# A change to a kernel

A Trainium2 kernel in raw Bass. Each change is traced through the code before it is run; then its result is given, and at the end why.

## The inputs

From the reference program:

~~~python
kernel_name = 'mk_sandwich_d1_jaxref_r4_ad9cb4'
~~~

The reference program's inputs, by name, type and shape:

~~~text
L0_attn_x: float32 [8, 1024, 256]
L0_attn_W_DQ: float32 [256, 64]
L0_attn_W_UQ: float32 [64, 256]
L0_attn_W_QR: float32 [64, 128]
L0_attn_W_DKV: float32 [256, 64]
L0_attn_W_UK: float32 [64, 256]
L0_attn_W_UV: float32 [64, 256]
L0_attn_W_KR: float32 [256, 8]
L0_attn_W_O: float32 [256, 256]
L0_ffn_integration_weight: float32 [256]
L0_ffn_mu: float32 [256]
L0_ffn_router_w1: float32 [256, 64]
L0_ffn_router_b1: float32 [64]
L0_ffn_router_w2: float32 [64, 8]
L0_ffn_router_b2: float32 [8]
L0_ffn_halt_w1: float32 [256, 64]
L0_ffn_halt_b1: float32 [64]
L0_ffn_halt_w2: float32 [64, 1]
L0_ffn_halt_b2: float32 [1]
L0_ffn_expert_w1: float32 [8, 512, 64]
L0_ffn_expert_b1: float32 [8, 64]
L0_ffn_expert_w2: float32 [8, 64, 768]
L0_ffn_expert_b2: float32 [8, 768]
L0_ffn_shared_w1: float32 [512, 64]
L0_ffn_shared_b1: float32 [64]
L0_ffn_shared_w2: float32 [64, 768]
L0_ffn_shared_b2: float32 [768]
L0_ffn_shared_weight: float32 []
L0_ffn_refine_w1: float32 [256, 512]
L0_ffn_refine_b1: float32 [512]
L0_ffn_refine_w2: float32 [512, 256]
L0_ffn_refine_b2: float32 [256]
~~~

## The kernel

This version passes the check below. Parts that the changes do not touch are left out, as marked.

~~~python
from contextlib import ExitStack
import numpy as np
import concourse.bass as bass
from concourse import mybir
F32 = mybir.dt.float32
# ... lines 6 to 11 stand in the diff
BATCH, SEQ, D = 8, 1024, 256
TOKENS = BATCH * SEQ
TILES = SEQ // P
HEADS, HEAD, ROPE_DIM = 16, 16, 8
# ... lines 16 to 19 left out
QK_UP = 16.0
PV_LAG = 3
PROB_SETS = 4
BLOCK = 512
BT = BLOCK // P
EXPERTS, HIDDEN = 8, 64
MC = EXPERTS * HIDDEN // P
HALF_STEP = 0.05
def attention(nc, x_dram, consts_dram, w_dram, x1_dram):
# ... lines 29 to 35 left out
    BLOCKS = 3
# ... lines 37 to 55 left out
        for t, (kind, half, i) in PROJECTION.items():
            job_at[(b - 1) * STEPS + t] = (kind, b, half, i)
        for t, (kind, half, i) in OUTPUT.items():
# ... lines 59 to 66 left out
    with ExitStack() as ctx:
        def sb(name, shape, dt=F32):
            return ctx.enter_context(nc.sbuf_tensor(name, shape, dt))
        def sem(name):
            return ctx.enter_context(nc.semaphore(name))
        psum = ctx.enter_context(nc.psum_tensor("psum_a", [P, 8, 512], F32))
        ACC_BANK, WORK_BANK = 4, 6
# ... lines 74 to 116 left out
        raw = probs[:].rearrange("p s u n -> p (s u n)")
# ... lines 118 to 158 left out
        def _(sp):
# ... lines 160 to 208 left out
            for w in range(-1, BATCH + 1):
# ... lines 210 to 216 left out
                if after + 1 < BATCH:
                    sp.wait_ge(job_done, number[("XT", after, 1, 1)] + 1)
# ... lines 219 to 228 left out
        def _(pool):
# ... lines 230 to 261 left out
            def x_scale(b):
                pool.wait_ge(x_stats_ready, b + 1)
                pool.tensor_tensor(x_rstd[:], x_veps[:], half_neg[:], ALU.pow).then_inc(x_rstd_ready, 1)
# ... lines 265 to 283 left out
        def _(act):
            def read_out(job):
# ... lines 286 to 320 left out
                act.activation(dst, src, ACT.Copy).then_inc(act_evac, 1)
            def exponentials(s, u):
# ... lines 323 to 327 left out
                act.activation(probs[:, s % PROB_SETS, 2 * u:2 * u + 2, q0:512], psum[:, 2 * u:2 * u + 2, q0:512], ACT.Exp,
                               scale=exp_scale).then_inc(exp_done, 1)
            def copy_acc(gci):
# ... lines 331 to 333 left out
                act.activation(acc_sb[:, gci % 2, :], psum[:, ACC_BANK + gci % 2, :], ACT.Copy).then_inc(acc_copied, 1)
# ... lines 335 to 345 left out
        def _(dve):
# ... lines 347 to 353 left out
            shares = ((w_latent[:, 0], w_latent[:, 1], raw_latent, 1.0), (w_kr[:, 0], w_kr[:, 1], raw_kr, 1.0),
# ... lines 355 to 434 left out
            def x_row_stats(b, tiles):
                dve.wait_ge(x_loaded, 16 * (b + 1))
                for t in tiles:
                    last = dve.bn_stats(x_stats[:, t, :], x_in[:, t, :])
                if t == TILES - 1:
                    then_wait(last)
            def x_moments(b):
                spread_of(x_stats, TILES, x_mean[:], x_veps[:]).then_inc(x_stats_ready, 1)
            def x_normalize(b, tiles):
                dve.wait_ge(x_rstd_ready, b + 1)
                for t in tiles:
                    last = dve.tensor_scalar(x_in[:, t, :], x_in[:, t, :], x_mean[:, t:t + 1], x_rstd[:, t:t + 1],
                                             ALU.subtract, ALU.mult)
                if t == TILES - 1:
                    last.then_inc(xn_ready, 1)
# ... lines 450 to 488 left out
        def _(pe):
# ... lines 490 to 504 left out
            def run(job):
                kind, b, half, i = job
                bank = psum[:, WORK_BANK + number[job] % 2, :]
# ... lines 508 to 512 left out
                if kind in ("KR", "LAT"):
                    w = w_kr if kind == "KR" else w_latent
                    out = bank[0:40] if kind == "KR" else bank
                    for k in range(2):
                        pe.wait_ge(dve_evac, dve_value[("XT", b, half, k)])
# ... lines 518 to 526 left out
                if kind == "V":
                    for n in range(2):
                        rows = slice(128 * (2 * i + n), 128 * (2 * i + n) + 128)
# ... lines 530 to 535 left out
                if kind == "OR":
                    for n in range(2):
                        rows = slice(128 * (2 * i + n), 128 * (2 * i + n) + 128)
# ... lines 539 to 587 left out
def mixture(nc, x1_dram, consts_dram, w_dram, xf_dram, row_scale):
    blk_v = x1_dram.rearrange("(i t p) d -> i p t d", p=P, t=BT)
    xf_v = xf_dram.rearrange("(i t p) d -> i p t d", p=P, t=BT)
    BLOCKS = TOKENS // BLOCK
    G3 = 3 * D
    SLOTS = 3
# ... lines 594 to 630 stand in the diff
    GELS = 3
    gel_turn = {job: n for n, job in enumerate(hidden)}
    lower_value, made = {}, 0
    for job in hidden:
        made += 2 if job[3] == EDGE else 1
        lower_value[job] = made
    shared = [job for job in jobs if job[0] == "H" and job[3] == SHARED]
    shared_turn = {job: n for n, job in enumerate(shared)}
    with ExitStack() as ctx:
        def sb(name, shape, dt=F32):
            return ctx.enter_context(nc.sbuf_tensor(name, shape, dt))
        def sem(name):
            return ctx.enter_context(nc.semaphore(name))
        psum = ctx.enter_context(nc.psum_tensor("psum_f", [P, 8, 512], F32))
# ... lines 645 to 649 left out
        w2 = sb("w2", [P, 2, FULL, G3], F32R)
        w2y = sb("w2y", [P, 2, G3], F32R)
        w2z = sb("w2z", [P, 2, G3], F32R)
        ws2 = sb("ws2", [P, 2, G3], F32R)
        halt_w2 = sb("halt_w2", [P, 1])
        halt_b2 = sb("halt_b2", [P, 1])
        wr1 = sb("wr1", [P, 2, 2, HIDDEN], F32R)
# ... lines 657 to 659 left out
        mu = sb("mu_all", [P, D])
        share = sb("share", [P, 4])
        spread_w = sb("spread_w", [P, 5, P], BF16)
# ... lines 663 to 670 stand in the diff
        ctx_t = sb("ctx_t", [P, 2, 4, BLOCK], F32R)
        gel = sb("gel", [P, GELS + 1, BLOCK])
        picked = sb("picked", [P, 2, 2, 2, 4, P], F32R)
        gates = sb("gates", [P, 2, SLOTS, 2 * D])
        soft_b = sb("soft_b", [P, 2, SLOTS, D])
        tmp = sb("tmp", [P, SLOTS, D])
        xm = sb("xm", [P, BT, D])
        router_h = sb("router_h", [HIDDEN, BLOCK])
        onehot = sb("onehot", [P, BT, P])
        alpha = sb("alpha", [P, 2, BT, SLOTS])
        coef = sb("coef", [P, 2, 2, BT, SLOTS])
        gap = sb("gap", [P, 2, BT])
        haltv = sb("haltv", [P, 2, 2, BT])
# ... lines 684 to 698 left out
        x_loaded = [sem(f"f_x_loaded{q}") for q in range(XS)]
        xm_ready = sem("f_xm_ready")
        xf_stored = [sem(f"f_xf_stored{q}") for q in range(XS)]
# ... lines 702 to 705 left out
        act_read = sem("f_act_read")
        dve_read = sem("f_dve_read")
# ... lines 708 to 713 left out
        upper_picked = sem("f_upper_picked")
        lower_picked = sem("f_lower_picked")
# ... lines 716 to 718 left out
        unit_done = sem("f_unit_done")
        def bank(job):
            return psum[:, number[job] % 3, :]
        def job_ready(eng, job):
            eng.wait_ge(job_done, number[job] + 1)
        def act_took(eng, job):
            eng.wait_ge(act_read, act_value[job])
        def dve_took(eng, job):
            eng.wait_ge(dve_read, dve_value[job])
        def bank_read(eng, job):
# ... lines 729 to 740 stand in the diff
        raw_s2u = soft_b[:, 1].rearrange("p s n -> p (s n)")
        raw_spread = gel[:].rearrange("p g n -> p (g n)")[:, 0:5 * P].rearrange("p (i n) -> p i n", i=5)
        W = w_dram
        loads = [(ident[:], consts_dram["ident"]), (lower_no[:], consts_dram["lower_no"].partition_broadcast(P))]
        for c in range(4):
            rows = slice(P * c, P * c + P)
            loads.append((raw_w1[c][:, 0:384].rearrange("p (e h) -> p e h", e=6),
                          W["expert_w1"][1:7, rows, :].rearrange("e p h -> p e h")))
            loads.append((raw_w1[c][:, 384:448], W["expert_w1"][0, rows, :]))
            loads.append((raw_w1[c][:, 448:512], W["expert_w1"][7, rows, :]))
            loads.append((raw_w1[c][:, 512:576], W["shared_w1"][rows]))
# ... lines 752 to 757 stand in the diff
            for r in (0, 64):
                loads.append((raw_e[r:r + 64, i], W["expert_w2"][e]))
            for r in ((64, 96), (0, 32))[i]:
                loads.append((raw_z[r:r + EXPERTS, i], W["expert_b2"]))
            loads.append((raw_spread[64 * i:64 * i + EXPERTS], consts_dram["spread"][i]))
# ... lines 763 to 769 stand in the diff
            (raw_s2[96:97], W["shared_b2"].unsqueeze(0)),
            (halt_w2[64:128], W["halt_w2"]),
            (halt_b2[:], W["halt_b2"].partition_broadcast(P)),
            (raw_r1, W["router_w1"].rearrange("(k p) h -> p k h", p=P)),
            (br1[:], W["router_b1"].unsqueeze(1)),
            (wr2[:], W["router_w2"]),
            (br2[:], W["router_b2"].partition_broadcast(P)),
            (mu[:], W["mu"].partition_broadcast(P)),
            (share[:, 0:1], W["shared_weight"].partition_broadcast(P)),
# ... lines 779 to 781 left out
        def _(sp):
            for k in range(XS):
                sp.dma_start(xs[:, k], blk_v[k]).then_inc(x_loaded[k], 16)
            sp.wait_ge(cleared, 1)
# ... lines 786 to 792 stand in the diff
                    sp.dma_start(xs[:, k % XS], blk_v[k + XS]).then_inc(x_loaded[k % XS], 16)
            for q in range(XS):
                sp.wait_ge(xf_stored[q], 16 * len(range(q, BLOCKS, XS)))
        @block.gpsimd
        def _(pool):
# ... lines 798 to 803 left out
            def x_scale(k):
                pool.wait_ge(stats_ready, k + 1)
                pool.tensor_tensor(rstd[:, k], veps[:], half_neg[:], ALU.pow).then_inc(rstd_ready, 1)
# ... lines 807 to 813 stand in the diff
                    pool.tensor_tensor(low[64:128, 0], g[64:128], up[64:128, 4].bitcast(F32), ALU.subtract).then_inc(lower_made, 1)
                    pool.wait_ge(lower_made, lower_value[job])
                else:
                    pool.tensor_tensor(low[:, 1 + m], g, up[:, 1 + m].bitcast(F32), ALU.subtract).then_inc(lower_made, 1)
            def pick_lower(n):
# ... lines 819 to 832 stand in the diff
                    pool.wait_ge(xn_ready, k + 1)
                if n >= 4:
                    pool.wait_ge(unit_done, n - 3)
# ... lines 836 to 876 stand in the diff
            act.activation(share[:, 1:2], share[:, 0:1], ACT.Tanh, scale=0.5).then_inc(share_tanh, 1)
            act.wait_ge(weights_ready, 1)
            def read_out(job):
                kind, k, it, i = job
                src = bank(job)
                job_ready(act, job)
                if kind == "XT":
                    act.activation(ctx_t[:, 0, i], src, ACT.Copy).then_inc(act_read, 1)
                if kind == "RT":
                    act.activation(router_h[:], src[0:HIDDEN], ACT.Gelu, bias=br1[:]).then_inc(act_read, 1)
                if kind == "LG":
                    if k > 0:
                        act.wait_ge(onehot_ready, k)
                    act.activation(lg_in[:], src[:, 0:BT * EXPERTS].rearrange("p (t e) -> p t e", t=BT), ACT.Copy).then_inc(act_read, 1)
                if kind == "HT":
# ... lines 892 to 912 stand in the diff
                        act.activation(low[64:128, 4], src[0:64], ACT.Gelu, bias=b[0:64])
                        act.activation(low[0:64, 0], src[64:128], ACT.Gelu, bias=b[64:128])
                        act.activation(up[64:128, 4], src[64:128], ACT.Gelu, bias=b[64:128]).then_inc(act_read, 1)
# ... lines 916 to 922 stand in the diff
                act.wait_ge(slot_done, SLOTS * n + s + 1)
                act.activation(gates[:, n % 2, s, first:2 * D], psum[:, AG_BANK + s, first:2 * D], ACT.Tanh,
                               scale=0.5).then_inc(gate_read, 1)
            def softplus(n, slots):
                act.wait_ge(slot_done, SLOTS * n + slots.stop)
                src = soft_psum[:, slots.start * D:slots.stop * D]
                act.activation(soft_b[:, n % 2, slots], src.rearrange("p (s n) -> p s n", n=D), ACT.Softplus).then_inc(b_read, 1)
            for item in order:
                if item[0] == "slot":
                    _, n, s = item
# ... lines 933 to 942 left out
                if item[0] == "MT":
                    k = item[1]
                    act.wait_ge(gap_ready, k + 1)
                    act.activation(gap[:, 1], gap[:, 0], ACT.Tanh, scale=0.5).then_inc(gap_tanh, 1)
        @block.vector
        def _(dve):
            dve.wait_ge(weights_in, 16 * len(loads))
            split = [0]
            def after(ins):
                split[0] += 1
                ins.then_inc(split_step, 1)
                dve.wait_ge(split_step, split[0])
# ... lines 955 to 961 stand in the diff
            after(dve.tensor_copy(w2y[:], raw_e))
            for parts, src in shares:
                dve.tensor_tensor(parts[:, 1], src, parts[:, 0].bitcast(F32), ALU.subtract)
            for i, rows, r in ((0, slice(0, 64), 96), (1, slice(64, 128), 32)):
                dve.tensor_tensor(w2z[rows, i], raw_e[rows, i], w2y[rows, i].bitcast(F32), ALU.subtract)
                last = dve.tensor_tensor(w2z[r:r + EXPERTS, i], raw_z[r:r + EXPERTS, i], w2z[r:r + EXPERTS, i].bitcast(F32), ALU.subtract)
            after(last)
            after(dve.tensor_copy(ws2[64:65, 1], ws2[64:65, 0].bitcast(F32)))
            after(dve.tensor_copy(ws2[64:128, 0], raw_s2u[64:128]))
# ... lines 971 to 989 left out
            def x_row_stats(k):
                dve.wait_ge(x_loaded[k % XS], 16 * (k // XS + 1))
                for t in range(BT):
                    last = dve.bn_stats(stats[:, t, :], xs[:, k % XS, t, :])
                then_wait(last)
                dve.tensor_tensor(moments[:, 0], stats[:, :, 1], stats[:, :, 4], ALU.add)
                dve.tensor_tensor(moments[:, 1], stats[:, :, 1], stats[:, :, 4], ALU.subtract)
                then_wait(dve.tensor_tensor(moments[:, 2], stats[:, :, 2], stats[:, :, 5], ALU.add))
                dve.tensor_scalar(mean[:, k], moments[:, 0], 0.5, None, ALU.mult)
                dve.tensor_scalar(moments[:, 2], moments[:, 2], 1.0 / D, EPS, ALU.mult, ALU.add)
                then_wait(dve.tensor_tensor(moments[:, 1], moments[:, 1], moments[:, 1], ALU.mult))
                dve.scalar_tensor_tensor(out=veps[:], in0=moments[:, 1], scalar=0.25, in1=moments[:, 2],
                                         op0=ALU.mult, op1=ALU.add).then_inc(stats_ready, 1)
            def x_normalize(k):
                dve.wait_ge(rstd_ready, k + 1)
                for t in range(BT):
                    last = dve.tensor_scalar(xs[:, k % XS, t, :], xs[:, k % XS, t, :], mean[:, k, t:t + 1], rstd[:, k, t:t + 1],
                                             ALU.subtract, ALU.mult)
                last.then_inc(xn_ready, 1)
            def x_lower(k, it, c):
                job = ("XT", k, it, c)
                act_took(dve, job)
# ... lines 1012 to 1018 stand in the diff
                other = lg[:].unsqueeze(2).to_broadcast([P, BT, EXPERTS, EXPERTS])
                own = lg[:].unsqueeze(3).to_broadcast([P, BT, EXPERTS, EXPERTS])
                before = lower_no[:].unsqueeze(1).to_broadcast([P, BT, EXPERTS, EXPERTS])
                first, second = onehot[:, :, 0:EXPERTS], onehot[:, :, 64:64 + EXPERTS]
                then_wait(dve.tensor_tensor(lg[:], lg_in[:], br2[:].unsqueeze(1).to_broadcast([P, BT, EXPERTS]), ALU.add))
                dve.tensor_tensor(above[:], other, own, ALU.is_gt)
                then_wait(dve.tensor_tensor(level[:], other, own, ALU.is_ge))
                then_wait(dve.tensor_tensor(level[:], level[:], before, ALU.mult))
                then_wait(dve.tensor_tensor(above[:], above[:], level[:], ALU.max))
                then_wait(dve.tensor_reduce(rank[:], above[:], mybir.AxisListType.X, ALU.add))
                then_wait(dve.tensor_scalar(chosen[:], rank[:], 1.5, None, ALU.is_lt))
                then_wait(dve.tensor_tensor(level[:], chosen[:].unsqueeze(2).to_broadcast([P, BT, EXPERTS, EXPERTS]), before, ALU.mult))
                then_wait(dve.tensor_reduce(earlier[:], level[:], mybir.AxisListType.X, ALU.add))
                if k > 0:
                    job_ready(dve, ("MT", k - 1, 0, 0))
                dve.scalar_tensor_tensor(out=first, in0=earlier[:], scalar=0.0, in1=chosen[:], op0=ALU.is_equal, op1=ALU.mult)
                last = dve.scalar_tensor_tensor(out=second, in0=earlier[:], scalar=1.0, in1=chosen[:], op0=ALU.is_equal, op1=ALU.mult)
                last.then_inc(onehot_ready, 1)
                dve.wait_ge(onehot_ready, k + 1)
                then_wait(dve.tensor_tensor(rank[:], first, second, ALU.subtract))
                then_wait(dve.tensor_tensor(rank[:], rank[:], lg[:], ALU.mult))
                dve.tensor_reduce(gap[:, 0], rank[:], mybir.AxisListType.X, ALU.add).then_inc(gap_ready, 1)
            def expert_shares(k):
                dve.wait_ge(gap_tanh, k + 1)
                dve.tensor_scalar(alpha[:, k % 2, :, 1], gap[:, 1], share[:, 2:3], share[:, 2:3], ALU.mult, ALU.add)
                then_wait(dve.tensor_scalar(alpha[:, k % 2, :, 2], gap[:, 1], share[:, 3:4], share[:, 2:3], ALU.mult, ALU.add))
            def coefficients(k, it):
                act_took(dve, ("HT", k, it, 0))
                h, c = haltv[:, it], coef[:, it]
                then_wait(dve.tensor_scalar(h[:, 1], h[:, 0], 0.5, 0.5, ALU.mult, ALU.add))
                then_wait(dve.tensor_tensor(c[:, 0], alpha[:, k % 2], h[:, 1].unsqueeze(2).to_broadcast([P, BT, SLOTS]), ALU.mult))
                then_wait(dve.tensor_scalar(c[:, 1], c[:, 0], HALF_STEP if it == 0 else 0.5 * HALF_STEP, None, ALU.mult))
            def mask_columns(k):
                job = ("MT", k, 0, 0)
                job_ready(dve, job)
# ... lines 1054 to 1083 stand in the diff
                if n > 0:
                    dve.wait_ge(unit_done, n)
                dve.wait_ge(xm_ready, n + 1)
                dve.wait_ge(b_read, 2 * n + 2)
                dve.wait_ge(gate_read, SLOTS * n + SLOTS)
                if it == 0:
                    then_wait(dve.scalar_tensor_tensor(out=tmp[:], in0=tg, scalar=1.0, in1=sp_b, op0=ALU.add, op1=ALU.mult))
# ... lines 1091 to 1099 left out
                    dve.tensor_tensor(x, x, tmp[:, 1], ALU.subtract).then_inc(unit_done, 1)
                else:
                    def wide(a):
                        return a.unsqueeze(1).to_broadcast([P, SLOTS, D])
# ... lines 1104 to 1107 left out
                    for s in range(SLOTS):
                        last = dve.scalar_tensor_tensor(out=x, in0=tmp[:, s], scalar=d[s], in1=x, op0=ALU.mult, op1=ALU.add)
                        if s < SLOTS - 1:
                            then_wait(last)
# ... lines 1112 to 1173 stand in the diff
            def bank_free(job):
                if number[job] >= 3:
                    bank_read(pe, jobs[number[job] - 3])
            def from_x(job, w, cols, width, chunks):
                _, k, it, _ = job
                for c in range(chunks):
                    dve_took(pe, ("XT", k, it, c))
# ... lines 1181 to 1186 left out
                    last = pe.matmul(out, w[:, 1, c, cols], x_hi, start=False, stop=(c == chunks - 1))
                return last
            def run(job):
                kind, k, it, i = job
                if kind == "H":
                    last = from_x(job, w1, slice(P * i, P * i + P), P, 4 if it else 2)
                if kind == "RT":
                    last = from_x(job, wr1, slice(0, HIDDEN), HIDDEN, 2)
                if kind == "XT":
# ... lines 1196 to 1205 stand in the diff
                    bank_free(job)
                    for t in range(BT):
                        last = pe.matmul(bank(job)[:, EXPERTS * t:EXPERTS * t + EXPERTS], router_h[:, tile_of(t)], wr2[:],
                                         start=True, stop=True)
                if kind == "HT":
                    act_took(pe, ("H", k, it, SHARED))
                    bank_free(job)
                    for t in range(BT):
                        last = pe.matmul(bank(job)[:, t:t + 1], gel[64:128, GELS, tile_of(t)], halt_w2[64:128], start=True, stop=True)
# ... lines 1215 to 1219 left out
                if kind == "SP":
                    s, place = divmod(i, 5)
# ... lines 1222 to 1226 left out
            def second_layer(n, s):
                k, it, t = unit_of(n)
                tok = tile_of(t)
# ... lines 1230 to 1234 left out
                def both(x, w, start=False, stop=False):
                    cols = w.rearrange("p (c n) -> p c n", n=D)
                    pe.matmul(soft_out, x, cols[:, 1], start=start, stop=stop)
                    return pe.matmul(gate_out, x, cols[:, 2] if it == 0 else cols[:, 0::2], start=start, stop=stop)
                if n > 0:
                    pe.wait_ge(gate_read, SLOTS * (n - 1) + s + 1)
                    if s != 1:
                        pe.wait_ge(b_read, 2 * (n - 1) + s // 2 + 1)
# ... lines 1243 to 1250 stand in the diff
                    pe.wait_ge(upper_picked, 2 * n + i + 1)
                    for m in range(FULL):
                        x = up[:, m + 1 - i]
                        both(x, w2[:, 0, m], start=(m == 0))
                        both(x, w2[:, 1, m])
                    both(up[:, 3 * i], w2z[:, i])
                    pe.wait_ge(lower_picked, 2 * n + i + 1)
                    for m in range(FULL):
                        both(low[:, m + i], w2[:, 0, m])
# ... lines 1260 to 1266 left out
def refine(nc, x1_dram, consts_dram, w_dram, xf_dram, row_scale, out_dram):
# ... lines 1268 to 1270 left out
    BLOCKS = TOKENS // BLOCK
    mean, rstd = row_scale[:, 0], row_scale[:, 1]
    BUFS, AHEAD = 6, 4
    order = []
# ... lines 1275 to 1284 left out
    with ExitStack() as ctx:
        def sb(name, shape, dt=F32):
            return ctx.enter_context(nc.sbuf_tensor(name, shape, dt))
        def sem(name):
            return ctx.enter_context(nc.semaphore(name))
        psum = ctx.enter_context(nc.psum_tensor("psum_r", [P, 8, 512], F32))
# ... lines 1291 to 1303 left out
        hid = sb("hid_r", [P, 2, 2, MC, BLOCK], F32R)
        gel = sb("gel_r", [P, 2, BLOCK])
# ... lines 1306 to 1318 left out
        act_read = sem("r_act_read")
        dve_read = sem("r_dve_read")
# ... lines 1321 to 1328 left out
        def bank(job):
            return psum[:, number[job] % 8, :]
        def job_ready(eng, job):
            eng.wait_ge(job_done, number[job] + 1)
        W = w_dram
        loads = [(ident[:], consts_dram["ident"]),
# ... lines 1335 to 1341 left out
        def _(sp):
# ... lines 1343 to 1365 left out
            for q in range(BUFS):
                sp.wait_ge(stored[q], 16 * len(range(q, BLOCKS, BUFS)))
        @block.gpsimd
        def _(pool):
# ... lines 1370 to 1372 left out
            for k in range(BLOCKS + 2):
                if k < BLOCKS:
                    for m in range(MC):
                        pool.wait_ge(act_read, act_value[("H", k, m)])
# ... lines 1377 to 1388 left out
        def _(act):
            act.wait_ge(weights_ready, 1)
            for job in order:
                kind, k, i = job
                if kind == "XT":
                    job_ready(act, job)
                    act.activation(ctx_t[:, k % 2, 0, i], bank(job), ACT.Copy).then_inc(act_read, 1)
                if kind == "H":
# ... lines 1397 to 1400 left out
                    act.activation(hid[:, k % 2, 0, i], bank(job), ACT.Gelu, bias=bf1[:, i:i + 1]).then_inc(act_read, 1)
        @block.vector
        def _(dve):
            dve.wait_ge(weights_in, 16 * len(loads))
# ... lines 1405 to 1422 left out
            def x_lower(k):
                for c in range(2):
                    dve.wait_ge(act_read, act_value[("XT", k, c)])
                    dve.tensor_tensor(ctx_t[:, k % 2, 1, c], bank(("XT", k, c)), ctx_t[:, k % 2, 0, c].bitcast(F32),
                                      ALU.subtract).then_inc(dve_read, 1)
# ... lines 1428 to 1435 left out
            def add_refined(k):
                dve.wait_ge(biased, k + 1)
                for i in range(2):
                    job = ("RF", k, i)
                    job_ready(dve, job)
                    rows = y[:, k % BUFS, 2 * i:2 * i + 2, :]
                    dve.tensor_tensor(rows, bank(job).rearrange("p (t n) -> p t n", n=D), rows, ALU.add).then_inc(dve_read, 1)
                dve.wait_ge(dve_read, dve_value[("RF", k, 1)])
# ... lines 1444 to 1454 left out
            def scale(k):
# ... lines 1456 to 1471 left out
        def _(pe):
            pe.wait_ge(weights_ready, 1)
            for job in order:
                kind, k, i = job
                out = bank(job)
                if number[job] >= 8:
                    before = order[number[job] - 8]
                    if before[0] == "H":
                        pe.wait_ge(act_read, act_value[before])
                    else:
                        pe.wait_ge(dve_read, dve_value[before])
# ... lines 1483 to 1486 left out
                if kind == "H":
                    cols = slice(P * i, P * i + P)
                    for c in range(2):
                        pe.wait_ge(dve_read, dve_value[("XT", k, c)])
# ... lines 1491 to 1494 left out
                if kind == "RF":
                    pe.wait_ge(lower_made, MC * (k + 1))
                    for n in range(2):
                        t = 2 * i + n
                        rows = slice(P * t, P * t + P)
                        for m in range(MC):
                            up, low = hid[:, k % 2, 0, m, rows], hid[:, k % 2, 1, m, rows]
# ... lines 1502 to 1509 left out
def rope_tables():
# ... lines 1511 to 1515 left out
    up = np.float32(QK_UP)
# ... lines 1517 to 1552 left out
~~~

## The check

Each version is built for the chip and then run in the instruction-level simulator with its race detector on. The run must end, and the outputs must be finite and agree with the reference within bounds. A version can fail by a data race, a semaphore race, a deadlock, NaN or inf, wrong values, a read of memory that it has not written, or a refusal by the build. The simulator fills memory that was never written with NaN and refuses most reads of bytes that still belong to an earlier tile. The race detector takes semaphore waits and drains, with what follows from them, as order. Queue order serves between TensorE's matmuls and transposes, except in the row-tile case below; on another engine it does not order a compute instruction's write after an earlier compute instruction's read, whatever the distance. It also counts as data races, when nothing orders them, two engines on one PSUM bank and 32-partition quadrant, reads included; two matmuls from different row tiles of one tiling mode into one bank and quadrant; and two Pool instructions in which different Q7 cores both read or both write the same 16 partitions, the cores being counted from each operand's start partition. A wait on an engine's compute instruction covers its earlier compute instructions. Most reads of SBUF or PSUM bytes last written under another tensor's name are refused, padding included.

## Change 1, to the kernel above

~~~diff
--- before.py
+++ after.py
@@ -6,6 +6,7 @@
 F32R = mybir.dt.float32r
 F16 = mybir.dt.float16
 BF16 = mybir.dt.bfloat16
+F8 = mybir.dt.float8e4
 ALU = mybir.AluOpType
 ACT = mybir.ActivationFunctionType
 P = 128
@@ -594,37 +595,48 @@
     S_ROWS = 97
     FULL = 3
     EDGE, SHARED = 3, 4
-    XS = 3
+    XS, MASKS = 4, 3
     mean, rstd = row_scale[:, 0], row_scale[:, 1]
+    groups = [(0, 0)] + [g for k in range(BLOCKS - 1) for g in ((k + 1, 0), (k, 1))] + [(BLOCKS - 1, 1)]
+    first_unit = {g: BT * i for i, g in enumerate(groups)}
+    UNITS = BT * len(groups)
+    def unit_of(n):
+        return (*groups[n // BT], n % BT)
+    def beside(gi):
+        if gi == 0:
+            return "first", 1
+        if gi % 2 == 1:
+            return ("second", gi // 2) if gi + 1 < len(groups) else ("none", 0)
+        return ("first", gi // 2 + 1) if gi // 2 + 1 < BLOCKS else ("second", BLOCKS - 1)
+    def hid_set(k, it):
+        return 1 - it if (k, it) in ((0, 0), (BLOCKS - 1, 1)) else it
+    def first_x(k):
+        return [("XT", k, 0, 0), ("XT", k, 0, 1)]
     def first_layer(k):
-        return ([("RT", k, 0, 0), ("H", k, 0, SHARED), ("LG", k, 0, 0), ("H", k, 0, EDGE), ("HT", k, 0, 0)]
-                + [("H", k, 0, m) for m in range(FULL)])
-    def spreads(k):
-        return [("MT", k, 0, 0)] + [("SP", k, 0, i) for i in range(10)]
-    def second_input(k):
-        return ([("XT", k, 1, c) for c in range(4)] + [("H", k, 1, SHARED), ("H", k, 1, EDGE), ("HT", k, 1, 0)]
-                + [("H", k, 1, m) for m in range(FULL)])
-    def between(k):
-        if k + 1 == BLOCKS:
-            return [[] for _ in range(8)]
-        first, rows = first_layer(k + 1), spreads(k + 1)
-        return [[("XT", k + 1, 0, 0), ("XT", k + 1, 0, 1)], first[0:3], first[3:6], first[6:8],
-                rows[0:1], rows[1:4], rows[4:8], rows[8:11]]
-    order = [("XT", 0, 0, 0), ("XT", 0, 0, 1)] + first_layer(0) + spreads(0)
-    for k in range(BLOCKS):
-        fill, second = between(k), second_input(k)
+        return [[("RT", k, 0, 0), ("H", k, 0, SHARED), ("LG", k, 0, 0), ("H", k, 0, EDGE)],
+                [("HT", k, 0, 0), ("H", k, 0, 0), ("H", k, 0, 1), ("MT", k, 0, 0), ("SP", k, 0, 0), ("SP", k, 0, 1)],
+                [("H", k, 0, 2)] + [("SP", k, 0, i) for i in range(2, 10)]]
+    def fills(gi):
+        kind, k = beside(gi)
+        if kind == "first":
+            return [first_x(k)] + first_layer(k)
+        if kind == "second":
+            x_t = [("XT", k, 1, c) for c in range(4)]
+            early = 2 if k + 1 < BLOCKS else 0
+            return [x_t[:early], x_t[early:], [("H", k, 1, SHARED), ("H", k, 1, EDGE), ("H", k, 1, 0)],
+                    [("HT", k, 1, 0), ("H", k, 1, 1), ("H", k, 1, 2)]]
+        return [[], [], [], []]
+    order = first_x(0) + sum(first_layer(0), []) + fills(0)[0]
+    for gi in range(len(groups)):
+        behind = fills(gi)[1:] + (fills(gi + 1)[0:1] if gi + 1 < len(groups) else [[]])
         for t in range(BT):
-            order += [("slot", 8 * k + t, s) for s in range(SLOTS)] + fill[t]
-        order += second[0:7] + fill[4] + second[7:8] + fill[5] + second[8:9] + fill[6] + second[9:10] + fill[7]
-        for t in range(BT):
-            order += [("slot", 8 * k + 4 + t, s) for s in range(SLOTS)]
-    UNITS = 8 * BLOCKS
+            order += [("slot", BT * gi + t, s) for s in range(SLOTS)] + behind[t]
     jobs = [item for item in order if item[0] != "slot"]
     number = {job: n for n, job in enumerate(jobs)}
     def on_act(job):
-        return job[0] in ("XT", "RT", "H", "LG", "HT") or job[0] == "SP" and job[3] % 2 == 0
+        return job[0] in ("XT", "RT", "H", "LG", "HT") or job[0] == "SP"
     def on_dve(job):
-        return job[0] in ("XT", "MT") or job[0] == "SP" and job[3] % 2 == 1
+        return job[0] in ("XT", "MT")
     act_value = {job: n + 1 for n, job in enumerate([job for job in jobs if on_act(job)])}
     dve_value = {job: n + 1 for n, job in enumerate([job for job in jobs if on_dve(job)])}
     hidden = [job for job in jobs if job[0] == "H" and job[3] != SHARED]
@@ -663,8 +675,8 @@
         lower_no = sb("lower_no", [P, EXPERTS, EXPERTS])
         half_neg = sb("half_neg_f", [P, BT])
         xs = sb("xs", [P, XS, BT, D])
-        vs = sb("vs", [P, BT, D])
-        masks = sb("masks", [P, 4, 2, 5, BLOCK], mybir.dt.float8e4)
+        vs = sb("vs", [P, 2, BT, D])
+        masks = sb("masks", [P, MASKS, 2, 5, BLOCK], F8)
         mask_cols = sb("mask_cols", [P, BLOCK], BF16)
         hid = sb("hid", [P, 2, 2, 5, BLOCK], F32R)
         shid = sb("shid", [P, 2, 2, BLOCK], F32R)
@@ -729,12 +741,11 @@
             (dve_took if on_dve(job) else act_took)(eng, job)
         def tile_of(t):
             return slice(P * t, P * t + P)
-        def unit_of(n):
-            return n // 8, n % 8 // 4, n % 4
         raw = masks[:].rearrange("p a s m n -> p (a s m n)").bitcast(F32)
+        raw_vs = vs[:].rearrange("p a t n -> p (a t n)")
         raw_w1 = [raw[:, 640 * c:640 * c + 640] for c in range(4)]
-        raw_w2 = raw[:, 2560:4864].rearrange("p (m n) -> p m n", m=FULL)
-        raw_r1 = raw[:, 4864:4992].rearrange("p (k n) -> p k n", k=2)
+        raw_w2 = [raw_vs[:, 0:G3], raw_vs[:, G3:2 * G3], raw[:, 2560:2560 + G3]]
+        raw_r1 = raw[:, 3584:3712].rearrange("p (k n) -> p k n", k=2)
         raw_ez = gates[:].rearrange("p a s n -> p (a s n)").rearrange("p (f i n) -> p f i n", f=2, i=2)
         raw_e, raw_z = raw_ez[:, 0], raw_ez[:, 1]
         raw_s2 = soft_b[0:S_ROWS, 0].rearrange("p s n -> p (s n)")
@@ -752,6 +763,7 @@
             if c < 2:
                 loads.append((raw_w1[c][:, 576:640], W["halt_w1"][rows]))
         for m in range(FULL):
+            loads.append((raw_w2[m], W["expert_w2"][2 * m + 1:2 * m + 3].rearrange("f h n -> (f h) n")))
             loads.append((b1[:, m:m + 1], W["expert_b1"][2 * m + 1:2 * m + 3].rearrange("f h -> (f h)").unsqueeze(1)))
         for i, e in ((0, 0), (1, 7)):
             loads.append((b1[64 * i:64 * i + 64, EDGE:EDGE + 1], W["expert_b1"][e].unsqueeze(1)))
@@ -763,7 +775,6 @@
         loads += [
             (b1[0:64, SHARED:SHARED + 1], W["shared_b1"].unsqueeze(1)),
             (b1[64:128, SHARED:SHARED + 1], W["halt_b1"].unsqueeze(1)),
-            (raw_w2, W["expert_w2"][1:7].rearrange("(m f) h n -> (f h) m n", f=2)),
             (raw_s2[0:64], W["shared_w2"]),
             (raw_s2u[64:128], W["shared_w2"]),
             (raw_s2[64:65], W["shared_b2"].unsqueeze(0)),
@@ -786,7 +797,7 @@
             for dst, src in loads:
                 sp.dma_start(dst, src).then_inc(weights_in, 16)
             for k in range(BLOCKS):
-                sp.wait_ge(unit_done, 8 * k + 8)
+                sp.wait_ge(unit_done, first_unit[k, 1] + BT)
                 sp.dma_start(xf_v[k], xs[:, k % XS]).then_inc(xf_stored[k % XS], 16)
                 if k + XS < BLOCKS:
                     sp.wait_ge(xf_stored[k % XS], 16 * (k // XS + 1))
@@ -807,7 +818,7 @@
             def lower_parts(job):
                 _, k, it, m = job
                 act_took(pool, job)
-                up, low, g = hid[:, k % 2, 0], hid[:, k % 2, 1], gel[:, gel_turn[job] % GELS]
+                up, low, g = hid[:, hid_set(k, it), 0], hid[:, hid_set(k, it), 1], gel[:, gel_turn[job] % GELS]
                 if m == EDGE:
                     pool.tensor_tensor(low[0:64, 4], g[0:64], up[0:64, 0].bitcast(F32), ALU.subtract).then_inc(lower_made, 1)
                     pool.wait_ge(lower_made, lower_value[job] - 1)
@@ -819,14 +830,13 @@
                 k, it, t = unit_of(n)
                 if t == 0:
                     pool.wait_ge(lower_made, lower_value[("H", k, it, FULL - 1)])
-                    bank_read(pool, ("SP", k, 0, 9))
-                    bank_read(pool, ("SP", k, 0, 8))
+                    act_took(pool, ("SP", k, 0, 9))
                 for s in range(2):
                     if n >= 2:
                         pool.wait_ge(slot_done, SLOTS * (n - 2) + s + 2)
                     chunks, places = ((slice(1, 5), slice(1, 5)), (slice(0, 4), slice(0, 4)))[s]
-                    pool.tensor_tensor(picked[:, n % 2, s, 1], hid[:, k % 2, 1, chunks, tile_of(t)].bitcast(F32),
-                                       masks[:, k % 2, s, places, tile_of(t)], ALU.mult).then_inc(lower_picked, 1)
+                    pool.tensor_tensor(picked[:, n % 2, s, 1], hid[:, hid_set(k, it), 1, chunks, tile_of(t)].bitcast(F32),
+                                       masks[:, k % MASKS, s, places, tile_of(t)], ALU.mult).then_inc(lower_picked, 1)
             def x_minus_mu(n):
                 k, it, t = unit_of(n)
                 if it == 0:
@@ -836,41 +846,29 @@
                 pool.tensor_tensor(xm[:, t], xs[:, k % XS, t, :], mu[:], ALU.subtract).then_inc(xm_ready, 1)
             x_scale(0)
             pool.wait_ge(weights_ready, 1)
-            for n in range(4):
+            for n in range(BT):
                 x_minus_mu(n)
-            x_scale(1)
             for m in (EDGE, *range(FULL)):
                 lower_parts(("H", 0, 0, m))
+            x_scale(1)
             pick_lower(0)
-            for k in range(BLOCKS):
-                more = k + 1 < BLOCKS
-                n = 8 * k
-                pick_lower(n + 1)
-                if k > 0:
+            pick_lower(1)
+            for n in range(UNITS):
+                gi, t = divmod(n, BT)
+                kind, k = beside(gi)
+                hidden_jobs = [job for job in fills(gi)[1 + t] if job in gel_turn] if t < BT - 1 else []
+                if t == 2 and kind == "second" and k + 2 < BLOCKS:
+                    x_scale(k + 2)
+                if t == 2:
+                    for job in hidden_jobs:
+                        lower_parts(job)
+                if n + 2 < UNITS:
+                    pick_lower(n + 2)
+                if t < 2:
+                    for job in hidden_jobs:
+                        lower_parts(job)
+                if n >= 1 and n + 3 < UNITS:
                     x_minus_mu(n + 3)
-                pick_lower(n + 2)
-                x_minus_mu(n + 4)
-                pick_lower(n + 3)
-                x_minus_mu(n + 5)
-                if more:
-                    lower_parts(("H", k + 1, 0, EDGE))
-                    lower_parts(("H", k + 1, 0, 0))
-                x_minus_mu(n + 6)
-                if more:
-                    lower_parts(("H", k + 1, 0, 1))
-                    lower_parts(("H", k + 1, 0, 2))
-                x_minus_mu(n + 7)
-                if k + 2 < BLOCKS:
-                    x_scale(k + 2)
-                for m in (EDGE, *range(FULL)):
-                    lower_parts(("H", k, 1, m))
-                pick_lower(n + 4)
-                pick_lower(n + 5)
-                for u in range(4, 7):
-                    if n + u + 2 < UNITS:
-                        pick_lower(n + u + 2)
-                    if more:
-                        x_minus_mu(n + u + 4)
         @block.scalar
         def _(act):
             act.wait_ge(weights_in, 16 * len(loads))
@@ -892,21 +890,21 @@
                     act.activation(haltv[:, it, 0], src[:, 0:BT], ACT.Tanh, bias=halt_b2[:], scale=0.5).then_inc(act_read, 1)
                 if kind == "SP":
                     s, place = divmod(i, 5)
-                    act.activation(masks[:, k % 2, s, place], src, ACT.Copy, saturate=False).then_inc(act_read, 1)
+                    act.activation(masks[:, k % MASKS, s, place], src, ACT.Copy, saturate=False).then_inc(act_read, 1)
                 if kind == "H" and i == SHARED:
                     turn = shared_turn[job]
                     if turn > 0:
                         act.wait_ge(shared_lower_made, turn)
                     b = b1[:, SHARED:SHARED + 1]
                     act.activation(gel[:, GELS], src, ACT.Gelu, bias=b)
-                    act.activation(shid[0:64, k % 2, 1], src[0:64], ACT.Gelu, bias=b[0:64])
-                    act.activation(shid[0:64, k % 2, 0], src[0:64], ACT.Gelu, bias=b[0:64]).then_inc(act_read, 1)
+                    act.activation(shid[0:64, hid_set(k, it), 1], src[0:64], ACT.Gelu, bias=b[0:64])
+                    act.activation(shid[0:64, hid_set(k, it), 0], src[0:64], ACT.Gelu, bias=b[0:64]).then_inc(act_read, 1)
                 if kind == "H" and i != SHARED:
                     turn = gel_turn[job]
                     if turn >= GELS:
                         act.wait_ge(lower_made, lower_value[hidden[turn - GELS]])
                     b = b1[:, i:i + 1]
-                    up, low = hid[:, k % 2, 0], hid[:, k % 2, 1]
+                    up, low = hid[:, hid_set(k, it), 0], hid[:, hid_set(k, it), 1]
                     act.activation(gel[:, turn % GELS], src, ACT.Gelu, bias=b)
                     if i == EDGE:
                         act.activation(up[0:64, 0], src[0:64], ACT.Gelu, bias=b[0:64])
@@ -916,7 +914,7 @@
                     else:
                         act.activation(up[:, 1 + i], src, ACT.Gelu, bias=b).then_inc(act_read, 1)
             def gate(n, s):
-                it = n % 8 // 4
+                it = unit_of(n)[1]
                 first = D if it == 0 else 0
                 if s == 0 and n >= 2:
                     act.wait_ge(unit_done, n - 1)
@@ -955,7 +953,8 @@
             dve.tensor_scalar(halt_b2[:], halt_b2[:], 0.5, None, ALU.mult)
             dve.tensor_copy(spread_w[:], raw_spread)
             shares = [(w1[:, :, c], raw_w1[c]) for c in range(4)]
-            shares += [(w2, raw_w2), (ws2[0:S_ROWS], raw_s2), (wr1, raw_r1)]
+            shares += [(w2[:, :, m], raw_w2[m]) for m in range(FULL)]
+            shares += [(ws2[0:S_ROWS], raw_s2), (wr1, raw_r1)]
             for parts, src in shares:
                 dve.tensor_copy(parts[:, 0], src)
             dve.tensor_copy(w2z[:], raw_z)
@@ -1012,7 +1011,7 @@
                 dve.tensor_tensor(ctx_t[:, 1, c], bank(job), ctx_t[:, 0, c].bitcast(F32), ALU.subtract).then_inc(dve_read, 1)
             def shared_lower(k, it):
                 act_took(dve, ("H", k, it, SHARED))
-                dve.tensor_tensor(shid[64:128, k % 2, 0], gel[0:64, GELS], shid[0:64, k % 2, 0].bitcast(F32),
+                dve.tensor_tensor(shid[64:128, hid_set(k, it), 0], gel[0:64, GELS], shid[0:64, hid_set(k, it), 0].bitcast(F32),
                                   ALU.subtract).then_inc(shared_lower_made, 1)
             def route(k):
                 act_took(dve, ("LG", k, 0, 0))
@@ -1054,30 +1053,21 @@
                 if k > 0:
                     job_ready(dve, ("SP", k - 1, 0, 9))
                 dve.tensor_copy(mask_cols[:], bank(job)).then_inc(dve_read, 1)
-            def spread_rows(k, first, stop):
-                for i in range(first, stop):
-                    job = ("SP", k, 0, i)
-                    if not on_dve(job):
-                        continue
-                    job_ready(dve, job)
-                    s, place = divmod(i, 5)
-                    dve.tensor_copy(masks[:, k % 2, s, place], bank(job), saturate=False).then_inc(dve_read, 1)
             def pick_upper(n):
                 k, it, t = unit_of(n)
                 if t == 0:
                     act_took(dve, ("H", k, it, FULL - 1))
-                    bank_read(dve, ("SP", k, 0, 9))
-                    bank_read(dve, ("SP", k, 0, 8))
+                    act_took(dve, ("SP", k, 0, 9))
                 for s in range(2):
                     if n >= 2:
                         dve.wait_ge(slot_done, SLOTS * (n - 2) + s + 2)
                     chunks, places = ((slice(0, 4), slice(0, 4)), (slice(1, 5), slice(1, 5)))[s]
-                    dve.tensor_tensor(picked[:, n % 2, s, 0], hid[:, k % 2, 0, chunks, tile_of(t)].bitcast(F32),
-                                      masks[:, k % 2, s, places, tile_of(t)], ALU.mult).then_inc(upper_picked, 1)
+                    dve.tensor_tensor(picked[:, n % 2, s, 0], hid[:, hid_set(k, it), 0, chunks, tile_of(t)].bitcast(F32),
+                                      masks[:, k % MASKS, s, places, tile_of(t)], ALU.mult).then_inc(upper_picked, 1)
             def integrate(n):
                 k, it, t = unit_of(n)
                 par = n % 2
-                x, v = xs[:, k % XS, t, :], vs[:, t, :]
+                x, v = xs[:, k % XS, t, :], vs[:, k % 2, t, :]
                 sp_b, ta, tg = soft_b[:, par], gates[:, par, :, 0:D], gates[:, par, :, D:2 * D]
                 c = [coef[:, it, 0, t, s:s + 1] for s in range(SLOTS)]
                 d = [coef[:, it, 1, t, s:s + 1] for s in range(SLOTS)]
@@ -1112,62 +1102,56 @@
                     last.then_inc(unit_done, 1)
             x_row_stats(0)
             x_normalize(0)
-            x_row_stats(1)
             for c in range(2):
                 x_lower(0, 0, c)
+            x_row_stats(1)
             shared_lower(0, 0)
             route(0)
+            mask_columns(0)
             x_normalize(1)
-            mask_columns(0)
-            spread_rows(0, 0, 10)
             expert_shares(0)
             coefficients(0, 0)
+            for c in range(2):
+                x_lower(1, 0, c)
             pick_upper(0)
-            for k in range(BLOCKS):
-                more = k + 1 < BLOCKS
-                n = 8 * k
-                pick_upper(n + 1)
-                if k > 0:
-                    integrate(n - 1)
-                pick_upper(n + 2)
-                if more:
+            pick_upper(1)
+            for n in range(UNITS):
+                gi, t = divmod(n, BT)
+                kind, k = beside(gi)
+                next_kind, next_k = beside(gi + 1) if t == 3 and gi + 1 < len(groups) else ("none", 0)
+                if t == 2:
+                    integrate(n)
+                if n + 2 < UNITS:
+                    pick_upper(n + 2)
+                if t == 0 and kind == "second":
+                    for c in range(2 if k + 1 < BLOCKS else 0, 4):
+                        x_lower(k, 1, c)
+                if t == 1 and kind == "first":
+                    mask_columns(k)
+                if next_kind == "first":
                     for c in range(2):
-                        x_lower(k + 1, 0, c)
-                integrate(n)
-                pick_upper(n + 3)
-                if more:
-                    shared_lower(k + 1, 0)
-                integrate(n + 1)
-                integrate(n + 2)
-                integrate(n + 3)
-                for c in range(4):
-                    x_lower(k, 1, c)
-                if more:
-                    route(k + 1)
-                shared_lower(k, 1)
-                if more:
-                    mask_columns(k + 1)
-                coefficients(k, 1)
-                if more:
-                    spread_rows(k + 1, 0, 7)
-                    expert_shares(k + 1)
-                    coefficients(k + 1, 0)
-                if k + 2 < BLOCKS:
-                    x_row_stats(k + 2)
-                pick_upper(n + 4)
-                if more:
-                    spread_rows(k + 1, 7, 10)
-                pick_upper(n + 5)
-                if k + 2 < BLOCKS:
-                    x_normalize(k + 2)
-                integrate(n + 4)
-                pick_upper(n + 6)
-                integrate(n + 5)
-                pick_upper(n + 7)
-                integrate(n + 6)
-                if more:
-                    pick_upper(n + 8)
-            integrate(UNITS - 1)
+                        x_lower(next_k, 0, c)
+                if next_kind == "second" and next_k + 1 < BLOCKS:
+                    for c in range(2):
+                        x_lower(next_k, 1, c)
+                if t != 2:
+                    integrate(n)
+                if kind == "first":
+                    if t == 0:
+                        shared_lower(k, 0)
+                        route(k)
+                    if t == 1:
+                        expert_shares(k)
+                        coefficients(k, 0)
+                if kind == "second":
+                    if t == 1:
+                        shared_lower(k, 1)
+                        if k + 2 < BLOCKS:
+                            x_row_stats(k + 2)
+                    if t == 2:
+                        coefficients(k, 1)
+                        if k + 2 < BLOCKS:
+                            x_normalize(k + 2)
         @block.tensor
         def _(pe):
             pe.wait_ge(weights_ready, 1)
@@ -1196,10 +1180,10 @@
                     if it == 0:
                         pe.wait_ge(xn_ready, k + 1)
                     bank_free(job)
-                    src = xs[:, k % XS] if i < 2 else vs
+                    src = xs[:, k % XS] if i < 2 else vs[:, k % 2]
                     for t in range(BT):
                         if it == 1:
-                            pe.wait_ge(unit_done, 8 * k + t + 1)
+                            pe.wait_ge(unit_done, first_unit[k, 0] + t + 1)
                         last = pe.transpose(bank(job)[:, tile_of(t)], src[:, t, P * (i % 2):P * (i % 2) + P], ident[:])
                 if kind == "LG":
                     act_took(pe, ("RT", k, 0, 0))
@@ -1243,8 +1227,8 @@
                 if s == 0:
                     if t == 0:
                         pe.wait_ge(shared_lower_made, shared_turn[("H", k, it, SHARED)] + 1)
-                    both(shid[:, k % 2, 0, tok], ws2[:, 0], start=True)
-                    last = both(shid[0:S_ROWS, k % 2, 1, tok], ws2[0:S_ROWS, 1], stop=True)
+                    both(shid[:, hid_set(k, it), 0, tok], ws2[:, 0], start=True)
+                    last = both(shid[0:S_ROWS, hid_set(k, it), 1, tok], ws2[0:S_ROWS, 1], stop=True)
                 else:
                     i = s - 1
                     up, low = picked[:, n % 2, i, 0], picked[:, n % 2, i, 1]
~~~

### Trace

1. Hunks in order.
- `F8` names float8e4.
- `XS, MASKS = 4, 3`: `xs` gets 4 slots, `masks` 3 instead of 4.
- New `groups`, `first_unit`, `unit_of`, `beside`, `hid_set`, `fills`, `order`. All SP jobs go to ACT.
- `vs` gains a leading 2; `masks` shrinks.
- Raw staging: `raw_w2` is now a list over `raw_vs` and `raw`; `raw_r1` moves to 3584.
- The single `raw_w2` load becomes three.
- sp waits `first_unit[k, 1] + BT`.
- Pool, ACT, DVE and PE: indices become `hid_set(k, it)`, `k % MASKS`, `vs[:, k % 2]`; the Pool and DVE loops are rewritten.

2. Space per partition. `vs` goes from 4·256·4 = 4096 to 8192 B; `xs` gains 4096 B; `masks` goes from 4·2·5·512 = 20480 to 15360 B. Net growth is 3072 B. The total includes hidden lines (645 to 649, 657 to 659, 684 to 698), so it cannot be formed.

3. Staging. `raw` holds 15360/4 = 3840 floats. `raw_w1` ends at 2560, `raw_w2[2]` covers 2560:3328, `raw_r1` covers 3584:3712; all fit. `raw_vs` has 2048 floats and 2·768 = 1536 are used. `expert_w2[2m+1:2m+3]` as `(f h) n` gives 128 rows, matching the former `(m f)` order. `w2[:, :, m]` is [P,2,768], so `parts[:, 0]` is [P,768]. Does anything write `vs` or `masks` before the split has read them? `masks` is written by ACT after `weights_ready`, and `vs` by `integrate` on DVE, behind the `after` waits. That closes it.

4. Groups: G0=(0,0), G1=(1,0), G2=(0,1), G3=(2,0), G4=(1,1), ..., G29=(15,0), G30=(14,1), G31=(15,1); BLOCKS=16. `beside(0)` = first 1; `beside(1)` = second 0; `beside(2)` = first 2; `beside(3)` = second 1; `beside(28)` = first 15; `beside(29)` = second 14; for 30, 30//2+1=16, so second 15; `beside(31)` = none. Apart from the XT jobs in `fills(gi)[0]`, each group's input from G1 on is filled beside the group before it.

5. Can `hid` be overwritten while live? `hid_set`: (0,0)→1, (1,0)→0, (0,1)→1, (2,0)→0, (1,1)→1, ..., (15,0)→0, (14,1)→1, (15,1)→0. Sets alternate by group. ACT writes G1's set 0 beside G0, whose set is 1. H jobs for G2 (set 1) are made beside G1, after unit n=4; the last readers of set 1 are picks of unit 3 (Pool, DVE) and the matmuls on `shid`. ACT guards: `H` EDGE waits only `job_ready` and `gel` turn. PE issues G2's H SHARED after slots of unit 6 (behind[2] is fills[3]; behind[0]=fills[1], behind[1]=fills[2], so after unit 5's slots). Unit 5's slots wait `upper_picked` and `lower_picked` for unit 5, later on both queues than unit 3's picks, so `job_done` of H covers those reads. `shid` reads by PE of unit 3 precede in queue order. For "first" fills, H SHARED and EDGE come at behind[0], after unit 8 slots, which wait for picks of 8, later than 7. It closes for G0 too: no pick or `shid` matmul had read set 0 yet.

6. `masks[k % 3]`: SP jobs of k=3 are written beside G4=(1,1), into slot 0, last read by G2=(0,1), units 8 to 11. SP at behind[1] follows unit 17. Closed by the picks. Block 1 in slot 1 is read in G4, block 2 in slot 2; distinct.

7. `xs` slots: block 4 loads into slot 0 after `xf_stored[0]` reaches 16, after G2. `x_row_stats(4)` runs beside second 2, G5 (t=1). The sp order waits `unit_done` 12, well before. `x_row_stats(k+2)` for k=14 is skipped. Are stats and norms complete in order? x 0 and 1 in the prologue, x 2 beside G1, read by `first_x(2)` at the end of G1: fills(2)[0] sits in behind[3] of G1, unit 7. `x_normalize(2)` is at t=2 of G1 (n=6) after `integrate(6)`. Good.

8. `x_scale(k+2)` on Pool at t=2, second, waits `stats_ready`; DVE gives it after `integrate(5)` and `pick_upper(7)`. Pool then does pick_lower(8), which needs slot_done of 6. No cycle. `veps` is single: `x_row_stats(1)` writes `veps` while Pool's `x_scale(0)` reads it; `x_normalize(0)` waits `rstd_ready` 1 beforehand. Prologue Pool moved `x_scale(1)` after `lower_parts`; those need ACT's H(0,0), which need RT, XT and `x_lower(0,0)`, all before DVE's `x_normalize(1)`. DVE's `route(0)` and `mask_columns(0)` precede it too; of block 0's first-layer H jobs only H 2 stands after MT. MT needs `onehot_ready` from route. H 2 needs its XT parts lowered and `bank_free`, SP needs `dve_took` of MT and `bank_free`; MT's bank needs `mask_columns(0)`, which runs before. Closes.

9. Prologue `x_lower(1,0,c)`: XT(1,0) is at the end of the initial order. It needs `ctx_t` free: ACT waits there are unprinted (at "XT" none printed). ACT writes `ctx_t[:, 0, i]` once `job_done` of XT(1,0,i) is up. Readers of the old `ctx_t`: PE's RT and H of block 0, earlier in PE order, so covered; DVE's older `x_lower` read is before PE's `dve_took`. DVE writes `ctx_t[:,1,c]` after `act_took`, after the same. But with "early" = 2, XT(k,1,0..1) is issued at the end of the preceding group; the last `from_x` of the first kind is `H 2` at behind[2], earlier. Good. After second H 2 in behind[2], `first_x` in behind[3]. Good.

10. XT(0,1,c) early at behind[3] of G0, after unit 3's slots; PE waits `unit_done` 1..4. DVE at n=3: `pick_upper(5)`, then `next_kind == "second"` runs `x_lower(0, 1, c)` for c=0,1 before `integrate(3)` (t != 2). 

11. Following that question with numbers. `beside(1)` is ("second", 0), since `gi % 2 == 1` gives k = 1//2 = 0, and `next_k + 1 < BLOCKS` holds, so DVE does enter `x_lower(0, 1, 0)` at n=3. Its first act is `act_took(dve, job)`, a wait for ACT's read of XT(0,1,0). ACT's `read_out` starts with `job_ready(act, job)`, a wait for PE's `job_done`. PE, in XT with it=1, runs `pe.wait_ge(unit_done, first_unit[k, 0] + t + 1)` for t=0..3. `first_unit[0, 0]` is 0, so at t=3 it needs `unit_done` 4.

12. Who raises `unit_done`? Each it=0 `integrate` ends in one `.then_inc(unit_done, 1)`. By n=3 DVE has issued `integrate(0)`, `integrate(1)`, `integrate(2)`: the count is 3. `integrate(3)` stands under `if t != 2:`, after the `x_lower` block in the same trip. DVE is one in-order stream, so the fourth increment is behind the wait. The cycle is DVE waits ACT, ACT waits PE, PE waits DVE. Could an older `act_read` count pass the wait? `act_value` numbers ACT's jobs in `jobs` order and ACT issues them in that order, so the count cannot reach XT(0,1,0) without it.

13. Does the same happen for a middle block? `beside(3)` is second 1; (1,0) is G1, units 4 to 7, finished before n=11 asks for `unit_done` 8. That is free. The last: (15,0) is G29 directly before G30, but `early` is 0 for k=15, so its XT is lowered at t=0 of G30 after `integrate(119)`. Block 0 has the same adjacency, G0 straight before G1, yet `early` is 2.

14. Other rewrites, briefly: `vs[:, k % 2]` for block 2 in G3 follows block 0's G2; block 3 in G5 follows G4. SP all on ACT matches `act_took(..., ("SP", k, 0, 9))`. ACT and DVE reading XT banks are as before.

15. Weighing: the cycle at n=3 is fixed by program order, on every schedule, and no race was found ahead of it. The prologue and units 0 to 2 should run; then DVE, ACT and PE are expected to stop for ever. The forecast is a deadlock.

Verdict before the run: it deadlocks (chance of passing: 4 in 100).

### Result

The version deadlocked.

~~~text
DeadlockException: Deadlock detected!
simulate(): machine quiescent with 13 timeline(s) still parked — deadlock:
  Core 0: PE waits for DVE, DVE waits for ACT, ACT waits for PE.
  Core 0: PE is stuck at I-21591 (Matmult, kernel.py:1187): f_unit_done (Sem165) is 3 and must be >= 4. DVE I-17212 (TensorTensor, kernel.py:1090) would add 1, but comes 13 instructions after I-17191, where DVE is stuck; 124 more instructions would add to it.
  Core 0: DVE is stuck at I-17191 (TensorTensor, kernel.py:1011): f_act_read (Sem152) is 40 and must be >= 41. ACT I-14222 (Activation, kernel.py:882) would add 1, but ACT is stuck at it; 439 more instructions would add to it.
  Core 0: ACT is stuck at I-14222
~~~

## Trying a fix

Steps 11 and 12 found it: `f_act_read` 40 of 41 is DVE's `x_lower(0, 1, 0)`; `f_unit_done` 3 of 4 is PE's transpose. The lowering must follow `integrate(3)`. Likewise, G0 beside G1 and G30 beside G31 share `coef[:, it]`, which `coefficients` overwrites early; `hid_set` must separate them.

~~~diff
--- before.py
+++ after.py
@@ -1044,5 +1044,5 @@
             def coefficients(k, it):
                 act_took(dve, ("HT", k, it, 0))
-                h, c = haltv[:, it], coef[:, it]
+                h, c = haltv[:, it], coef[:, hid_set(k, it)]
                 then_wait(dve.tensor_scalar(h[:, 1], h[:, 0], 0.5, 0.5, ALU.mult, ALU.add))
                 then_wait(dve.tensor_tensor(c[:, 0], alpha[:, k % 2], h[:, 1].unsqueeze(2).to_broadcast([P, BT, SLOTS]), ALU.mult))
@@ -1070,6 +1070,6 @@
                 x, v = xs[:, k % XS, t, :], vs[:, k % 2, t, :]
                 sp_b, ta, tg = soft_b[:, par], gates[:, par, :, 0:D], gates[:, par, :, D:2 * D]
-                c = [coef[:, it, 0, t, s:s + 1] for s in range(SLOTS)]
-                d = [coef[:, it, 1, t, s:s + 1] for s in range(SLOTS)]
+                c = [coef[:, hid_set(k, it), 0, t, s:s + 1] for s in range(SLOTS)]
+                d = [coef[:, hid_set(k, it), 1, t, s:s + 1] for s in range(SLOTS)]
                 if n > 0:
                     dve.wait_ge(unit_done, n)
@@ -1132,9 +1132,9 @@
                     for c in range(2):
                         x_lower(next_k, 0, c)
+                if t != 2:
+                    integrate(n)
                 if next_kind == "second" and next_k + 1 < BLOCKS:
                     for c in range(2):
                         x_lower(next_k, 1, c)
-                if t != 2:
-                    integrate(n)
                 if kind == "first":
                     if t == 0:
~~~

`integrate(3)` needs only unit 3's slots and reads, which stand before the transposes, so `unit_done` reaches 4. The XT and MT order on `dve_read` is unchanged. Alternating `coef` sets keep units 2, 3 and 123 on their own coefficients, and no space is added. The risk is a left-out line of `integrate` that reads `coef` directly, or a race in the later groups that the stop hid. A pass is the likelier outcome. Chance of passing: 85 in 100.

The patched version passed the check.

The run confirms that the cycle is gone and that the check passes; the patched version was not run on a chip. The patch cures the fault and keeps the early transposes. It gives up lowering ahead of `integrate(n)` in blocks 1 to 14, where confining the move to `next_k == 0` would do. The `coef` hunks were not tested alone. "needs only unit 3's slots and reads" is false: `integrate(3)` also waits for `xm_ready` 4.

## Why change 1 failed

The deciding rule comes from the code: a wait must not precede, on one in-order stream, the increment it depends on. Before the change `integrate(n + 3)` stood ahead of the `x_lower(k, 1, c)` loop, and `coefficients` for the next group came after it too.

A chip would hang too: the Trainium skill's page on debugging hangs names an unsatisfiable set of semaphore waits as a cause.

The trace in hindsight. The forecast was right, with the right cause; steps 11 and 12 decided it.

Step 5 is false in "PE issues G2's H SHARED after slots of unit 6": `behind[1]` is `fills(1)[2]`, so it follows unit 5, as its own parenthesis ends. Its conclusion stands, since unit 5 is later than unit 3.

Step 9 is false in "ACT waits there are unprinted": the XT branch of `read_out` is printed whole, and its only wait is `job_ready(act, job)`.

Step 14 passes over `coef[:, it]`, which the change leaves indexed by `it` although G0 and G1, and G30 and G31, now share that index side by side. By the printed lines `coefficients` would replace values that unit 123 still uses as `d[s]`; for units 2 and 3 the lines of `integrate` that use the values are left out. No run shows this alone.

Step 2 left its total open because of left-out lines; the simulation starting settles that the build accepted the space. The failing run stopped at n=3, so the later-block checks in steps 6, 7, 13 and 14 were first run in the patched version, which passed.

To carry over. When a reordering moves a job earlier across a group boundary, check the first and last groups by hand. Where the producing group is directly adjacent, see whether the consumer's wait now precedes, on its own engine, the increment that feeds it, and whether a buffer indexed by the old alternation is now shared by neighbours.
